# A change to a kernel

A Trainium2 kernel in raw Bass. Each change is traced through the code before it is run; then its result is given, and at the end why.

## The inputs

From the reference program:

~~~python
kernel_name = 'mk_vit_tower_d1_tok_img256_r4_cb7ea9'
~~~

The reference program's inputs, by name, type and shape:

~~~text
x: float32 [4, 64, 128, 64]
L0_tok_W: float32 [64, 1152]
L0_attn_wq: float32 [64, 64]
L0_attn_wk: float32 [64, 64]
L0_attn_wv: float32 [64, 64]
L0_attn_wa: float32 [64, 128]
L0_attn_wg: float32 [64, 64]
L0_attn_wo: float32 [64, 64]
L0_attn_gn_weight: float32 [64]
L0_attn_gn_bias: float32 [64]
L0_attn_bias: float32 [64]
L0_ffn_gate_w: float32 [64, 8]
L0_ffn_gate_b: float32 [8]
L0_ffn_W1: float32 [8, 64, 128]
L0_ffn_b1: float32 [8, 128]
L0_ffn_W2: float32 [8, 128, 64]
L0_ffn_b2: float32 [8, 64]
~~~

## The kernel

This version passes the check below. Parts that the changes do not touch are left out, as marked.

~~~python
from contextlib import ExitStack
import concourse.bass as bass
from concourse import mybir
ALU = mybir.AluOpType
ACT = mybir.ActivationFunctionType
F32 = mybir.dt.float32
F32R = mybir.dt.float32r
BF16 = mybir.dt.bfloat16
AX_X = mybir.AxisListType.X
B, C, T, V = 4, 64, 128, 64
WIN, HOP = 16, 8
NF = WIN // 2 + 1
G = 2 * NF
NWIN = T // HOP
D = 64
E, H = 8, 128
EPS = 1e-5
P = 128
DLO = 4
DHI = D // DLO
NG = 8
NCH = 2 * B
CH = 512
PAIRS = E // 2
WARM = 14
RS = 2
def vit_layer(nc, x, W, wg, wo, gn_bias, attn_bias, gate_w, gate_b, W1, b1, W2, b2, dft, ident, center, rank, sel, out):
    ctx = ExitStack()
    with ctx:
        def sb(name, shape, dt=F32):
            return ctx.enter_context(nc.sbuf_tensor(name, shape, dt))
        def sem(name):
            return ctx.enter_context(nc.semaphore(name))
        x_sb = [sb(f"x_{par}", [P, NWIN + 1, 4, V]) for par in range(2)]
        warm = sb("warm", [P, 512], BF16)
        w_rows = sb("w_rows", [DLO * G, DHI, 2, C])
        dft_sb = sb("dft_sb", [DLO * G, DLO * WIN])
        w_eff = sb("w_eff", [P, 2, 4, D])
        ident_sb = sb("ident_sb", [P, P])
        center_sb = sb("center_sb", [P, P])
        wg_bd = sb("wg_bd", [P, P])
        wgc_bd = sb("wgc_bd", [P, P])
        wo_bd = sb("wo_bd", [P, P])
        gnb = sb("gnb", [P, 1])
        bias_b = sb("bias_b", [P, D])
        gate_b_b = sb("gate_b_b", [P, E])
        rank_b = sb("rank_b", [P, E])
        gw_raw = sb("gw_raw", [P, E])
        gw_r = sb("gw_r", [P, RS * E], F32R)
        w1_raw = sb("w1_raw", [P, E, H])
        w1_hi = sb("w1_hi", [P, E, H], F32R)
        w1_lo = sb("w1_lo", [P, E, H], F32R)
        w2_sb = sb("w2_sb", [P, E, D])
        b1_sb = sb("b1_sb", [P, E])
        b2_sb = sb("b2_sb", [P, PAIRS])
# ... lines 56 to 69 left out
        h2_all = sb("h2_all", [P, NCH * 4, D])
# ... lines 71 to 80 left out
        act_sb = sb("act_sb", [P, 4, CH])
        cwb_sb = sb("cwb_sb", [P, 2, CH])
        yw_sb = sb("yw_sb", [P, 2, CH])
        acc_sb = sb("acc_sb", [P, CH])
        fin_sb = sb("fin_sb", [P, CH])
        y_sb = sb("y_sb", [P, 4, D])
        o_sb = sb("o_sb", [P, 4, D])
        bank = [ctx.enter_context(nc.psum_tensor(f"bank{i}", [P, 512], F32)) for i in range(8)]
        HT_PS, HP_PS, GP_PS, ST_PS, WO_PS, LG_PS = (bank[i] for i in (0, 1, 2, 3, 4, 7))
        XT_PS = [bank[5], bank[6]]
        GATE_PS = [GP_PS] * 3 + [bank[6]]
        A_EARLY, A_LATE = [bank[0], bank[1], bank[0], bank[1]], [bank[4], bank[5], bank[0], bank[1]]
        CT_PS = [bank[5] if c < 4 else bank[7] for c in range(NCH)]
        CB_PS, Y_PS, OT_EARLY, OT_LATE = bank[2], [bank[3], bank[6]], bank[4], bank[7]
        x_first = sem("x_first")
        x_ld = [sem(f"x_ld_{par}") for par in range(2)]
        w_ld, id_ld, wg_ld, wo_ld, vec_ld, w1_ld, w2_ld, sel_ld = (
            sem(n) for n in "w_ld id_ld wg_ld wo_ld vec_ld w1_ld w2_ld sel_ld".split())
        warm_set, zeroed, w_twice = sem("warm_set"), sem("zeroed"), sem("w_twice")
        weff_mm, weff_ready, wgc_mm, wgc_ready = (sem(n) for n in "weff_mm weff_ready wgc_mm wgc_ready".split())
        wo_ready, gw_ready, w1_ready, sel_ready = (sem(n) for n in "wo_ready gw_ready w1_ready sel_ready".split())
        tok_done, hT_ready, hp_done, hg_done, h_ready, var1, rstd1, g_ready, tanh_done = (
            sem(n) for n in "tok_done hT_ready hp_done hg_done h_ready var1 rstd1 g_ready tanh_done".split())
        s_ready, st_done, sT_ready, wo_done, hb_ready, h2_ready, var2, rstd2, xn_ready, xh_ready, xl_ready = (
            sem(n) for n in "s_ready st_done sT_ready wo_done hb_ready h2_ready var2 rstd2 xn_ready xh_ready xl_ready".split())
        xt_done, xT_ready, lg_done, z_ready, exp_done, cw_ready, ct_done, cwT_ready = (
            sem(n) for n in "xt_done xT_ready lg_done z_ready exp_done cw_ready ct_done cwT_ready".split())
        mm1_done, gelu_done, cb_done, cwb_ready, mm2_done, weighted, added, ot_done, y1_done, y_ready, out_st = (
            sem(n) for n in "mm1_done gelu_done cb_done cwb_ready mm2_done weighted added ot_done y1_done y_ready out_st".split())
        dve_step = sem("dve_step")
        def grp(ap):
            return ap.rearrange("p (j h d) -> p j h d", j=4, h=2)
        def is_first(c):
            return isinstance(c, int) and c == 0
        def move_w_eff(copy, half):
            rows = slice(64 * half, 64 * half + 64)
            for hop in range(2):
                p0 = HOP * hop + 4 * half
                for n, b in enumerate((HP_PS, GP_PS)):
                    src = b[rows, :].rearrange("c (h l p) -> c p l h", l=DLO, p=WIN)[:, p0:p0 + 4, :, :]
                    dst = w_eff[rows, hop, :, :].rearrange("c s (l m h) -> c s l m h", l=DLO, m=2)[:, :, :, n, :]
                    copy(dst, src).then_inc(weff_ready, 1)
        block = ctx.enter_context(nc.Block())
        @block.sync
        def _(sp):
            xv = x.rearrange("b c (m h s) v -> b h c m s v", h=2, s=4)
            def load_edge(b, done):
                for half in range(2):
                    sp.dma_start(x_sb[b % 2][64 * half:64 * half + 64, NWIN, :, :],
                                 x[b, :, T - 1:T, :].to_broadcast([C, 4, V])).then_inc(done, 16)
            def load_x(b, steps, done):
                for half in range(2):
                    sp.dma_start(x_sb[b % 2][64 * half:64 * half + 64, 0:NWIN, steps, :], xv[b, half, :, :, steps, :]
                                 ).then_inc(done, 16)
            wv = W.rearrange("(l h) (g c) -> l g h c", l=DLO, c=C)
            for l in (0, 2):
                sp.dma_start(w_rows[G * l:G * l + G, :, 0, :], wv[l]).then_inc(w_ld, 16)
            load_x(0, slice(0, 2), x_first)
            load_edge(0, x_first)
            load_x(0, slice(2, 4), x_ld[0])
            sp.wait_ge(zeroed, 2)
            for hi in range(2):
                sp.dma_start(wo_bd[64 * hi:64 * hi + 64, 64 * hi:64 * hi + 64], wo).then_inc(wo_ld, 16)
                sp.dma_start(gnb[64 * hi:64 * hi + 64, :], gn_bias.rearrange("(d o) -> d o", o=1)).then_inc(wo_ld, 16)
            load_x(1, slice(0, 4), x_ld[1])
            load_edge(1, x_ld[1])
            sp.dma_start(bias_b[:, :], attn_bias.rearrange("(o d) -> o d", o=1).to_broadcast([P, D])).then_inc(vec_ld, 16)
            sp.dma_start(gate_b_b[:, :], gate_b.rearrange("(o e) -> o e", o=1).to_broadcast([P, E])).then_inc(vec_ld, 16)
            sp.dma_start(rank_b[:, :], rank.to_broadcast([P, E])).then_inc(vec_ld, 16)
            sp.dma_start(b1_sb[:, :], b1.rearrange("e h -> h e"), allow_slow_non_contiguous=True).then_inc(vec_ld, 16)
            b2v = b2.rearrange("(k i) d -> i d k", i=2)
            for i in range(2):
                sp.dma_start(gw_raw[64 * i:64 * i + 64, :], gate_w).then_inc(vec_ld, 16)
                sp.dma_start(b2_sb[64 * i:64 * i + 64, :], b2v[i], allow_slow_non_contiguous=True).then_inc(vec_ld, 16)
            for hi in range(2):
                sp.dma_start(w1_raw[64 * hi:64 * hi + 64, :, :], W1.rearrange("e d h -> d e h")).then_inc(w1_ld, 16)
            for b in (2, 3):
                sp.wait_ge(tok_done, b - 1)
                load_x(b, slice(0, 4), x_ld[b % 2])
                load_edge(b, x_ld[b % 2])
                if b == 2:
                    sp.dma_start(sel_f[:, :, :], sel).then_inc(sel_ld, 16)
                    sp.dma_start(w2_sb[:, :, :], W2.rearrange("e h d -> h e d")).then_inc(w2_ld, 16)
            ov = out.rearrange("b (v h k j) d -> b h k v (j d)", h=2, k=2, j=4)
            with sp.Fori(0, B) as b:
                for hi in range(2):
                    sp.wait_ge(y_ready, 2 * b + hi + 1)
                    for j4 in range(2):
                        sp.dma_start(ov[b, hi, j4, :, :], o_sb[64 * j4:64 * j4 + 64, :, :].rearrange("v j d -> v (j d)")
                                     ).then_inc(out_st, 16)
            sp.wait_ge(out_st, 32 * NCH)
        @block.gpsimd
        def _(pool):
            for t in (wg_bd, wo_bd):
                nc.gpsimd.memset(t[:, :], 0.0).then_inc(zeroed, 1)
            nc.gpsimd.memset(expo[:, :], -0.5).then_inc(zeroed, 1)
            nc.gpsimd.memset(sel_sb[:, :, :].bitcast(F32), 0.0).then_inc(zeroed, 1)
            nc.gpsimd.memset(cwT_all[:, :].bitcast(F32), 0.0).then_inc(zeroed, 1)
            pool.wait_ge(zeroed, 3)
            pool.wait_ge(vec_ld, 16 * 8)
            def add_bias(b):
                pool.wait_ge(h_ready, b + 1)
                if b:
                    pool.wait_ge(h2_ready, b)
                nc.gpsimd.tensor_tensor(hb_sb[:, :, :], h_sb[:, :, :], bias_b[:, None, :].to_broadcast([P, NG, D]),
                                        ALU.add).then_inc(hb_ready, 1)
            def rsqrt(sm, ready, done, b):
                pool.wait_ge(ready, b + 1)
                nc.gpsimd.tensor_tensor(sm[:, 5, :], sm[:, 4, :], expo[:, :], ALU.pow).then_inc(done, 1)
            def low_part(b):
                pool.wait_ge(xn_ready, b + 1)
                pool.wait_ge(xh_ready, b + 1)
                nc.gpsimd.tensor_tensor(split_sb[:, :, 1, :], xn_sb[:, :, :], split_sb[:, :, 0, :], ALU.subtract
                                        ).then_inc(xl_ready, 1)
            def accumulate(c, k):
                pool.wait_ge(weighted, PAIRS * c + k + 1)
                dst = acc_sb if k < PAIRS - 1 else fin_sb
                if k > 1:
                    pool.wait_ge(added, 3 * c + k - 1)
                if k == PAIRS - 1 and not is_first(c):
                    pool.wait_ge(ot_done, c)
                nc.gpsimd.tensor_tensor(dst[:, :], yw_sb[:, k % 2, :], acc_sb[:, :], ALU.add).then_inc(added, 1)
            for b in range(3):
                if b:
                    rsqrt(sm2, var2, rstd2, b - 1)
                rsqrt(sm1, var1, rstd1, b)
                if b:
                    low_part(b - 1)
                add_bias(b)
            rsqrt(sm1, var1, rstd1, 3)
            rsqrt(sm2, var2, rstd2, 2)
            add_bias(3)
            accumulate(0, 1)
            low_part(2)
            accumulate(0, 2)
            accumulate(0, 3)
            rsqrt(sm2, var2, rstd2, 3)
            accumulate(1, 1)
            accumulate(1, 2)
            low_part(3)
            accumulate(1, 3)
            for c in range(2, 4):
                for k in range(1, PAIRS):
                    accumulate(c, k)
            with pool.Fori(4, NCH) as c:
                for k in range(1, PAIRS):
                    accumulate(c, k)
        @block.scalar
        def _(act):
            act.dma_start(dft_sb[:, :], dft).then_inc(w_ld, 16)
            wv = W.rearrange("(l h) (g c) -> l g h c", l=DLO, c=C)
            for l in (1, 3):
                act.dma_start(w_rows[G * l:G * l + G, :, 0, :], wv[l]).then_inc(w_ld, 16)
            act.dma_start(center_sb[:, :], center).then_inc(wg_ld, 16)
            act.wait_ge(zeroed, 3)
            for hi in range(2):
                act.dma_start(wg_bd[64 * hi:64 * hi + 64, 64 * hi:64 * hi + 64], wg).then_inc(wg_ld, 16)
            act.dma_start(ident_sb[:, :], ident).then_inc(id_ld, 16)
            act.wait_ge(weff_mm, 1)
            move_w_eff(nc.scalar.copy, 1)
            def evac_hT(b):
                act.wait_ge(tok_done, b + 1)
                if b:
                    act.wait_ge(hg_done, b)
                nc.scalar.activation(hT_sb[:, :], HT_PS[:, :], ACT.Copy).then_inc(hT_ready, 1)
            def evac_h(b):
                act.wait_ge(hp_done, b + 1)
                if b:
                    act.wait_ge(var1, b)
                    act.wait_ge(hb_ready, b)
                nc.scalar.activation(h_sb[:, :, :].rearrange("p g d -> p (g d)"), HP_PS[:, :], ACT.Copy).then_inc(h_ready, 1)
            def tanh(b):
                act.wait_ge(g_ready, b + 1)
                if b:
                    act.wait_ge(s_ready, b)
                nc.scalar.activation(th_sb[:, :], g_sb[:, :], ACT.Tanh, scale=0.5).then_inc(tanh_done, 1)
            def evac_sT(b):
                act.wait_ge(st_done, b + 1)
                if b:
                    act.wait_ge(wo_done, b)
                nc.scalar.activation(sT_sb[:, :], (WO_PS if b == 3 else ST_PS)[:, :], ACT.Copy).then_inc(sT_ready, 1)
            def high_part(b):
                act.wait_ge(xn_ready, b + 1)
                if b:
                    act.wait_ge(xt_done, 2 * b)
                nc.scalar.activation(split_sb[:, :, 0, :].bitcast(F32R), xn_sb[:, :, :], ACT.Copy).then_inc(xh_ready, 1)
            def evac_xT(b, half):
                act.wait_ge(xt_done, 2 * b + half + 1)
                c = 2 * b + half
                nc.scalar.activation(xT_all[:, c * CH:(c + 1) * CH], XT_PS[0 if b >= 2 else half][:, :], ACT.Copy
                                     ).then_inc(xT_ready, 1)
            def exp(g0, n, count):
                act.wait_ge(z_ready, count)
                nc.scalar.activation(lz[:, 2, g0:g0 + n, :], lz[:, 1, g0:g0 + n, :], ACT.Exp).then_inc(exp_done, 1)
            def evac_cwT(c):
                act.wait_ge(ct_done, c + 1)
                if c == 0:
                    act.wait_ge(zeroed, 5)
                nc.scalar.activation(cwT_all[0:RS * E, c * CH:(c + 1) * CH], CT_PS[c][0:RS * E, :], ACT.Copy
                                     ).then_inc(cwT_ready, 1)
            def moe(c, k, A):
                p = PAIRS * c + k
                for i in range(2):
                    e = 2 * k + i
                    act.wait_ge(mm1_done, E * c + e + 1)
                    if i == 0 and not (is_first(c) and k < 2):
                        act.wait_ge(mm2_done, p - 1)
                    nc.scalar.activation(act_sb[:, e % 4, :], A[e % 4][:, :], ACT.Gelu, bias=b1_sb[:, e:e + 1]
                                         ).then_inc(gelu_done, 1)
                act.wait_ge(cb_done, p + 1)
                if not (is_first(c) and k < 2):
                    act.wait_ge(weighted, p - 1)
                nc.scalar.activation(cwb_sb[:, k % 2, :], CB_PS[:, :], ACT.Copy).then_inc(cwb_ready, 1)
            evac_hT(0)
            for b in range(3):
                evac_h(b)
                if b:
                    high_part(b - 1)
                if b == 2:
                    exp(0, NG, 1)
                tanh(b)
                if b:
                    evac_hT(b + 1)
                    evac_sT(b)
                    evac_xT(b - 1, 0)
                    evac_xT(b - 1, 1)
                else:
                    evac_sT(b)
                    evac_hT(b + 1)
            evac_h(3)
            exp(NG, NG, 2)
            act.wait_ge(vec_ld, 16 * 8)
            nc.scalar.activation(table_sb[:, :], b1_sb[:, 0:1], ACT.Gelu)
            evac_cwT(0)
            moe(0, 0, A_EARLY)
            evac_cwT(1)
            moe(0, 1, A_EARLY)
            tanh(3)
            moe(0, 2, A_EARLY)
            evac_sT(3)
            high_part(2)
            moe(0, 3, A_EARLY)
            evac_xT(2, 0)
            moe(1, 0, A_EARLY)
            moe(1, 1, A_EARLY)
            evac_xT(2, 1)
            moe(1, 2, A_EARLY)
            moe(1, 3, A_EARLY)
            evac_cwT(2)
            high_part(3)
            moe(2, 0, A_EARLY)
            evac_cwT(3)
            moe(2, 1, A_EARLY)
            evac_xT(3, 0)
            moe(2, 2, A_EARLY)
            evac_xT(3, 1)
            moe(2, 3, A_EARLY)
            moe(3, 0, A_LATE)
            exp(0, 2 * NG, 3)
            moe(3, 1, A_LATE)
            moe(3, 2, A_LATE)
            moe(3, 3, A_LATE)
            evac_cwT(4)
            moe(4, 0, A_LATE)
            evac_cwT(5)
            moe(4, 1, A_LATE)
            evac_cwT(6)
            moe(4, 2, A_LATE)
            moe(4, 3, A_LATE)
            evac_cwT(7)
# ... lines 351 to 354 left out
        def _(dve):
            steps = [0]
            def link(ins):
                steps[0] += 1
                ins.then_inc(dve_step, 1)
                dve.wait_ge(dve_step, steps[0])
            nc.vector.memset(warm[:, :], 0.0).then_inc(warm_set, 1)
# ... lines 362 to 367 left out
            dve.wait_ge(wo_ld, 16 * 4)
            nc.vector.tensor_scalar(wo_bd[:, :], wo_bd[:, :], gnb[:, 0:1], 0.5, ALU.mult, ALU.mult).then_inc(wo_ready, 1)
            def prep_gate():
                dve.wait_ge(vec_ld, 16 * 8)
                link(nc.vector.tensor_copy(gw_r[:, 0:E], gw_raw[:, :]))
                nc.vector.tensor_tensor(gw_r[:, E:2 * E], gw_raw[:, :], gw_r[:, 0:E].bitcast(F32), ALU.subtract
                                        ).then_inc(gw_ready, 1)
            def prep_w1(part):
                es = slice(4 * part, 4 * part + 4)
                dve.wait_ge(w1_ld, 32)
                link(nc.vector.tensor_copy(w1_hi[:, es, :], w1_raw[:, es, :]))
                nc.vector.tensor_tensor(w1_lo[:, es, :], w1_raw[:, es, :], w1_hi[:, es, :].bitcast(F32), ALU.subtract
                                        ).then_inc(w1_ready, 1)
            def prep_sel():
                dve.wait_ge(sel_ld, 16)
                dve.wait_ge(zeroed, 4)
                nc.vector.tensor_copy(sel_sb[0:RS * E, :, :], sel_f[:, :, :]).then_inc(sel_ready, 1)
            def variance(src, st, sm, done, mean):
                for g in range(NG):
                    nc.vector.bn_stats(st[:, g, :], src[:, g, :]).then_inc(dve_step, 1)
                steps[0] += NG
                dve.wait_ge(dve_step, steps[0])
                me, m2e, mo, m2o = (st[:, :, k] for k in (1, 2, 4, 5))
                nc.vector.tensor_tensor(sm[:, 1, :], m2e, m2o, ALU.add).then_inc(dve_step, 1)
                if mean:
                    nc.vector.tensor_tensor(sm[:, 2, :], me, mo, ALU.add).then_inc(dve_step, 1)
                nc.vector.tensor_tensor(sm[:, 0, :], me, mo, ALU.subtract).then_inc(dve_step, 1)
                steps[0] += 3 if mean else 2
                dve.wait_ge(dve_step, steps[0])
                link(nc.vector.tensor_tensor(sm[:, 3, :], sm[:, 0, :], sm[:, 0, :], ALU.mult))
                link(nc.vector.scalar_tensor_tensor(sm[:, 0, :], sm[:, 3, :], D / 4.0, sm[:, 1, :], ALU.mult, ALU.add))
                nc.vector.tensor_scalar(sm[:, 4, :], sm[:, 0, :], 1.0 / D, EPS, ALU.mult, ALU.add).then_inc(done, 1)
                if mean:
                    nc.vector.tensor_scalar(sm[:, 3, :], sm[:, 2, :], 0.5, None, ALU.mult).then_inc(dve_step, 1)
                    steps[0] += 1
            def ln1_stats(b):
                dve.wait_ge(h_ready, b + 1)
                variance(h_sb, st1, sm1, var1, False)
            def scale_g(b):
                dve.wait_ge(rstd1, b + 1)
                dve.wait_ge(hg_done, b + 1)
                nc.vector.tensor_tensor(g_sb[:, :].rearrange("p (g d) -> p g d", g=NG),
                                        GATE_PS[b][:, :].rearrange("p (g d) -> p g d", g=NG),
                                        sm1[:, 5, :, None].to_broadcast([P, NG, D]), ALU.mult).then_inc(g_ready, 1)
            def silu(b):
                dve.wait_ge(tanh_done, b + 1)
                if b:
                    dve.wait_ge(st_done, b)
                nc.vector.scalar_tensor_tensor(s_sb[:, :], th_sb[:, :], 1.0, g_sb[:, :], ALU.add, ALU.mult
                                               ).then_inc(s_ready, 1)
            def residual(b):
                dve.wait_ge(wo_done, b + 1)
                dve.wait_ge(hb_ready, b + 1)
                nc.vector.tensor_tensor(h2_all[:, 8 * b:8 * b + 8, :].rearrange("p (h j) d -> p j h d", h=2),
                                        grp(WO_PS[:, :]), grp(hb_sb[:, :, :].rearrange("p g d -> p (g d)")),
                                        ALU.add).then_inc(h2_ready, 1)
            def ln2_stats(b):
                dve.wait_ge(h2_ready, b + 1)
                variance(h2_all[:, 8 * b:8 * b + 8, :], st2, sm2, var2, True)
            def ln2_center(b):
                dve.wait_ge(dve_step, steps[0])
                link(nc.vector.tensor_tensor(xc_sb[:, :, :], h2_all[:, 8 * b:8 * b + 8, :],
                                             sm2[:, 3, :, None].to_broadcast([P, NG, D]), ALU.subtract))
            def ln2_scale(b):
                dve.wait_ge(rstd2, b + 1)
                if b:
                    dve.wait_ge(xh_ready, b)
                    dve.wait_ge(xl_ready, b)
                nc.vector.tensor_tensor(xn_sb[:, :, :], xc_sb[:, :, :], sm2[:, 5, :, None].to_broadcast([P, NG, D]),
                                        ALU.mult).then_inc(xn_ready, 1)
            def logits(g0, n, count):
                dve.wait_ge(lg_done, count)
                lg = LG_PS[:, 16 * g0:16 * (g0 + n)].rearrange("p (g k e) -> p g k e", g=n, k=2)
                gs, bc = slice(g0, g0 + n), [P, n, E]
                link(nc.vector.tensor_tensor(lz[:, 0, gs, :], lg[:, :, 0, :], gate_b_b[:, None, :].to_broadcast(bc), ALU.add))
                link(nc.vector.tensor_tensor(lz[:, 3, gs, :], lg[:, :, 1, :], lz[:, 0, gs, :], ALU.add))
                link(nc.vector.tensor_reduce(lm[:, 0, gs], lz[:, 3, gs, :], AX_X, ALU.max))
                nc.vector.tensor_tensor(lz[:, 1, gs, :], lz[:, 3, gs, :], lm[:, 0, gs, None].to_broadcast(bc),
                                        ALU.subtract).then_inc(z_ready, 1)
            def route_first(g0, n, count):
                gs, bc = slice(g0, g0 + n), [P, n, E]
                z, ex, key, hot1 = (lz[:, k, gs, :] for k in (1, 2, 3, 4))
                dve.wait_ge(z_ready, count)
                link(nc.vector.scalar_tensor_tensor(key, z, 0.0, rank_b[:, None, :].to_broadcast(bc), ALU.is_equal, ALU.mult))
                link(nc.vector.tensor_reduce(lm[:, 3, gs], key, AX_X, ALU.max))
                link(nc.vector.tensor_tensor(hot1, key, lm[:, 3, gs, None].to_broadcast(bc), ALU.is_equal))
                dve.wait_ge(exp_done, count)
                link(nc.vector.tensor_reduce(lm[:, 1, gs], ex, AX_X, ALU.add))
                link(nc.vector.reciprocal(lm[:, 2, gs], lm[:, 1, gs]))
            def route_second(g0, n):
                gs, bc = slice(g0, g0 + n), [P, n, E]
                ex, key, hot1, rest = (lz[:, k, gs, :] for k in (2, 3, 4, 5))
                link(nc.vector.scalar_tensor_tensor(rest, hot1, -2.0, ex, ALU.mult, ALU.add))
                link(nc.vector.tensor_reduce(lm[:, 4, gs], rest, AX_X, ALU.max))
                link(nc.vector.tensor_tensor(key, rest, lm[:, 4, gs, None].to_broadcast(bc), ALU.is_equal))
                link(nc.vector.tensor_tensor(key, key, rank_b[:, None, :].to_broadcast(bc), ALU.mult))
                link(nc.vector.tensor_reduce(lm[:, 5, gs], key, AX_X, ALU.max))
                link(nc.vector.tensor_tensor(rest, key, lm[:, 5, gs, None].to_broadcast(bc), ALU.is_equal))
            def route_weights(g0, n, ct):
                gs, bc = slice(g0, g0 + n), [P, n, E]
                ex, key, hot1, hot2 = (lz[:, k, gs, :] for k in (2, 3, 4, 5))
                link(nc.vector.tensor_tensor(key, hot1, hot2, ALU.add))
                link(nc.vector.tensor_tensor(key, ex, key, ALU.mult))
                link(nc.vector.tensor_tensor(cw[:, gs, :], key, lm[:, 2, gs, None].to_broadcast(bc), ALU.mult))
                if ct:
                    dve.wait_ge(ct_done, ct)
                link(nc.vector.tensor_copy(cw_sp[:, gs, 0, :].bitcast(F32R), cw[:, gs, :]))
                nc.vector.tensor_tensor(cw_sp[:, gs, 1, :], cw[:, gs, :], cw_sp[:, gs, 0, :], ALU.subtract
                                        ).then_inc(cw_ready, 1)
            def weigh(c, k):
                p = PAIRS * c + k
                dve.wait_ge(mm2_done, p + 1)
                dve.wait_ge(cwb_ready, p + 1)
                if k == 0:
                    if not is_first(c):
                        dve.wait_ge(added, 3 * c)
                elif not (is_first(c) and k < 3):
                    if k == 3:
                        dve.wait_ge(added, 3 * c + 1)
                    else:
                        dve.wait_ge(added, 3 * c)
                nc.vector.scalar_tensor_tensor((acc_sb[:, :] if k == 0 else yw_sb[:, k % 2, :]), Y_PS[k % 2][:, :],
                                               b2_sb[:, k:k + 1], cwb_sb[:, k % 2, :], ALU.add, ALU.mult
                                               ).then_inc(weighted, 1)
            def finish(c, OT_PS):
                dve.wait_ge(ot_done, c + 1)
                ot = OT_PS[:, :].rearrange("p (j k d) -> p j k d", j=4, k=2)
                nc.vector.tensor_tensor(y_sb[:, :, :], ot[:, :, 0, :], h2_all[:, bass.ts(c, 4), :], ALU.add
                                        ).then_inc(y1_done, 1)
                dve.wait_ge(y1_done, c + 1)
                if not is_first(c):
                    dve.wait_ge(out_st, 32 * c)
                nc.vector.tensor_tensor(o_sb[:, :, :], ot[:, :, 1, :], y_sb[:, :, :], ALU.add).then_inc(y_ready, 1)
            for b in range(3):
                if b:
# ... lines 503 to 529 left out
            ln2_center(2)
            weigh(0, 1)
            ln2_scale(2)
            weigh(0, 2)
            route_first(NG, NG, 2)
            weigh(0, 3)
            route_second(NG, NG)
            residual(3)
            weigh(1, 0)
            ln2_stats(3)
            weigh(1, 1)
            route_weights(NG, NG, 2)
            weigh(1, 2)
            finish(0, OT_EARLY)
            ln2_center(3)
            ln2_scale(3)
            weigh(1, 3)
            weigh(2, 0)
            weigh(2, 1)
            weigh(2, 2)
            finish(1, OT_EARLY)
            logits(0, 2 * NG, 4)
            weigh(2, 3)
            weigh(3, 0)
            route_first(0, NG, 3)
            weigh(3, 1)
            route_second(0, NG)
            weigh(3, 2)
            route_weights(0, NG, 4)
            finish(2, OT_LATE)
            weigh(3, 3)
            route_first(NG, NG, 3)
            route_second(NG, NG)
            weigh(4, 0)
            route_weights(NG, NG, 4)
            weigh(4, 1)
            weigh(4, 2)
            finish(3, OT_LATE)
            weigh(4, 3)
            with dve.Fori(5, NCH) as c:
                weigh(c, 0)
                weigh(c, 1)
                weigh(c, 2)
                finish(c - 1, OT_LATE)
                weigh(c, 3)
            finish(NCH - 1, OT_LATE)
        @block.tensor
        def _(pe):
            mm = nc.tensor.matmul
            pe.wait_ge(warm_set, 1)
            def keep_warm(n, size=512):
                for _ in range(n):
                    mm(bank[7][:, 0:size], warm[:, 0:P], warm[:, 0:size], start=True, stop=True, skip_group_check=True)
            keep_warm(WARM)
            pe.wait_ge(w_ld, 16 * (DLO + 1))
            pe.wait_ge(w_twice, 1)
            for h in range(DHI):
                ins = mm((HP_PS, GP_PS)[h // 8][:, 64 * (h % 8):64 * (h % 8) + 64],
                         w_rows[:, h, :, :].rearrange("k r c -> k (r c)"), dft_sb[:, :],
                         start=h % 8 == 0, stop=h % 8 == 7, skip_group_check=True)
                if h < DHI - 1:
                    keep_warm(1, 128)
            ins.then_inc(weff_mm, 1)
            pe.wait_ge(wg_ld, 16 * 3)
            mm(ST_PS[:, 0:P], center_sb[:, :], wg_bd[:, :], start=True, stop=True).then_inc(wgc_mm, 1)
            def tokenize(b, steps=range(4)):
                if b == 0:
# ... lines 597 to 609 left out
                if steps[-1] == 3:
                    ins.then_inc(tok_done, 1)
            def h_and_gate(b):
                pe.wait_ge(hT_ready, b + 1)
                if b:
                    pe.wait_ge(h_ready, b)
                    pe.wait_ge(g_ready, b)
                if b == 3:
                    pe.wait_ge(xT_ready, 4)
                for jj in range(4):
                    ins = nc.tensor.transpose(HP_PS[:, P * jj:P * jj + P], hT_sb[:, P * jj:P * jj + P], ident_sb[:, :])
                ins.then_inc(hp_done, 1)
                for jj in range(4):
                    ins = mm(GATE_PS[b][:, P * jj:P * jj + P], hT_sb[:, P * jj:P * jj + P], wgc_bd[:, :],
                             start=jj == 0, stop=jj == 3, skip_group_check=True)
                ins.then_inc(hg_done, 1)
            def transpose_s(b):
                pe.wait_ge(s_ready, b + 1)
                if b:
                    pe.wait_ge(sT_ready, b)
                if b == 3:
                    pe.wait_ge(h2_ready, 3)
                for jj in range(4):
                    ins = nc.tensor.transpose((WO_PS if b == 3 else ST_PS)[:, P * jj:P * jj + P],
                                              s_sb[:, P * jj:P * jj + P], ident_sb[:, :])
                ins.then_inc(st_done, 1)
            def project_o(b):
                pe.wait_ge(sT_ready, b + 1)
                if b:
                    pe.wait_ge(h2_ready, b)
                for jj in range(4):
                    ins = mm(WO_PS[:, P * jj:P * jj + P], sT_sb[:, P * jj:P * jj + P], wo_bd[:, :],
                             start=jj == 0, stop=jj == 3, skip_group_check=True)
                ins.then_inc(wo_done, 1)
            def transpose_x(b, half):
                pe.wait_ge(xl_ready, b + 1)
                pe.wait_ge(xh_ready, b + 1)
                if b >= 2:
                    pe.wait_ge(xT_ready, 2 * b + half)
                    pe.wait_ge(cwT_ready, 2 * b - 2)
                elif b:
                    pe.wait_ge(xT_ready, half + 1)
                for j in range(4):
                    ins = nc.tensor.transpose(XT_PS[0 if b >= 2 else half][:, P * j:P * j + P],
                                              split_sb[:, 4 * half + j, :, :].rearrange("p k d -> p (k d)"), ident_sb[:, :])
                ins.then_inc(xt_done, 1)
            def gate_logits(b):
                pe.wait_ge(xT_ready, 2 * b + 2)
                if b:
                    pe.wait_ge(z_ready, min(b, 2))
                for g in range(NG):
                    t, o = (NG * b + g) * P, 16 * (NG * (b % 2) + g)
                    ins = mm(LG_PS[:, o:o + 16], xT_all[:, t:t + P], gw_r[:, :],
                             start=g == 0, stop=g == NG - 1, skip_group_check=True)
                ins.then_inc(lg_done, 1)
            def transpose_cw(c):
                pe.wait_ge(cw_ready, c // 2 + 1)
                if c < 4:
                    pe.wait_ge(xT_ready, (4, 4, 6, 6)[c])
                else:
                    pe.wait_ge(y_ready, (3, 3, 3, 4)[c - 4])
                if c:
                    pe.wait_ge(cwT_ready, c)
                g0 = (0, 4, 8, 12, 0, 4, 8, 12)[c]
                for j in range(4):
                    ins = nc.tensor.transpose(CT_PS[c][0:RS * E, P * j:P * j + P],
                                              cw_sp[:, g0 + j, :, :].rearrange("p k e -> p (k e)"), ident_sb[:, :])
                ins.then_inc(ct_done, 1)
            def hidden(c, e, A):
                n = E * c + e
                if is_first(c) and e < 2:
                    if e == 0:
                        pe.wait_ge(hT_ready, B)
                        pe.wait_ge(h_ready, B)
                        pe.wait_ge(w1_ready, 2)
                else:
                    pe.wait_ge(gelu_done, n - (1 if A is A_EARLY else 3))
                if isinstance(c, int) and c == 3 and e == 0:
                    pe.wait_ge(y_ready, 2)
                    pe.wait_ge(xT_ready, NCH)
                xs = xT_all[:, bass.ts(c, CH)]
                mm(A[e % 4][:, :], w1_hi[:, e, :], xs, start=True, stop=False)
                mm(A[e % 4][:, :], w1_lo[:, e, :], xs, start=False, stop=True).then_inc(mm1_done, 1)
            def broadcast(c, k):
                p = PAIRS * c + k
                if is_first(c) and k == 0:
                    pe.wait_ge(g_ready, 3)
                    pe.wait_ge(sel_ready, 1)
                else:
                    pe.wait_ge(cwb_ready, p)
                if k == 0:
                    pe.wait_ge(cwT_ready, c + 1 if isinstance(c, int) else NCH)
                mm(CB_PS[:, :], sel_sb[:, k, :], cwT_all[:, bass.ts(c, CH)], start=True, stop=True).then_inc(cb_done, 1)
            def project_pair(c, k):
                p = PAIRS * c + k
                if is_first(c) and k < 2:
                    if k == 0:
                        pe.wait_ge(w2_ld, 16)
                        pe.wait_ge(sT_ready, 3)
                        pe.wait_ge(xT_ready, 4)
                    else:
                        pe.wait_ge(g_ready, B)
                else:
                    pe.wait_ge(weighted, p - 1)
                pe.wait_ge(gelu_done, 2 * p + 2)
                for i in range(2):
                    e = 2 * k + i
                    ins = mm(Y_PS[k % 2][64 * i:64 * i + 64, :], w2_sb[:, e, :], act_sb[:, e % 4, :], start=True, stop=True)
                ins.then_inc(mm2_done, 1)
            def transpose_out(c, OT_PS):
                pe.wait_ge(added, 3 * c + 3)
                if is_first(c):
                    pe.wait_ge(h2_ready, B)
                else:
                    pe.wait_ge(y_ready, c)
                if isinstance(c, int):
                    if c == 2:
                        pe.wait_ge(z_ready, 3)
                    elif c == 3:
                        pe.wait_ge(cwT_ready, 7)
                for jj in range(4):
                    ins = nc.tensor.transpose(OT_PS[:, P * jj:P * jj + P], fin_sb[:, P * jj:P * jj + P], ident_sb[:, :])
                ins.then_inc(ot_done, 1)
            def moe(c, k, A):
                hidden(c, 2 * k, A)
                hidden(c, 2 * k + 1, A)
                broadcast(c, k)
                if k:
                    project_pair(c, k - 1)
                elif not is_first(c):
                    project_pair(c - 1, PAIRS - 1)
# ... lines 741 to 743 left out
            pe.wait_ge(wgc_ready, 1)
            pe.wait_ge(id_ld, 16)
            h_and_gate(0)
            tokenize(1, range(0, 3))
            transpose_s(0)
            tokenize(1, range(3, 4))
            pe.wait_ge(wo_ready, 1)
            project_o(0)
            for b in (1, 2):
                h_and_gate(b)
                tokenize(b + 1)
                transpose_s(b)
                transpose_x(b - 1, 0)
                transpose_x(b - 1, 1)
                project_o(b)
                if b == 1:
                    pe.wait_ge(gw_ready, 1)
                gate_logits(b - 1)
            h_and_gate(3)
            transpose_cw(0)
            moe(0, 0, A_EARLY)
            transpose_cw(1)
            moe(0, 1, A_EARLY)
            moe(0, 2, A_EARLY)
            transpose_s(3)
            moe(0, 3, A_EARLY)
            transpose_x(2, 0)
            moe(1, 0, A_EARLY)
            project_o(3)
            moe(1, 1, A_EARLY)
            transpose_x(2, 1)
            moe(1, 2, A_EARLY)
            transpose_out(0, OT_EARLY)
            moe(1, 3, A_EARLY)
            transpose_cw(2)
            gate_logits(2)
            moe(2, 0, A_EARLY)
            transpose_cw(3)
            moe(2, 1, A_EARLY)
            transpose_x(3, 0)
            moe(2, 2, A_EARLY)
            transpose_out(1, OT_EARLY)
            transpose_x(3, 1)
            moe(2, 3, A_EARLY)
            gate_logits(3)
            moe(3, 0, A_LATE)
            moe(3, 1, A_LATE)
            moe(3, 2, A_LATE)
            transpose_out(2, OT_LATE)
            moe(3, 3, A_LATE)
            transpose_cw(4)
            moe(4, 0, A_LATE)
            transpose_cw(5)
            moe(4, 1, A_LATE)
            transpose_cw(6)
            moe(4, 2, A_LATE)
            transpose_out(3, OT_LATE)
            moe(4, 3, A_LATE)
            transpose_cw(7)
            with pe.Fori(5, NCH) as c:
                moe(c, 0, A_LATE)
                moe(c, 1, A_LATE)
                moe(c, 2, A_LATE)
                transpose_out(c - 1, OT_LATE)
                moe(c, 3, A_LATE)
            project_pair(NCH - 1, PAIRS - 1)
            transpose_out(NCH - 1, OT_LATE)
_INS = {"x": "x", "W": "L0_tok_W", "wg": "L0_attn_wg", "wo": "L0_attn_wo", "gn_bias": "L0_attn_gn_bias",
        "attn_bias": "L0_attn_bias", "gate_w": "L0_ffn_gate_w", "gate_b": "L0_ffn_gate_b", "W1": "L0_ffn_W1",
        "b1": "L0_ffn_b1", "W2": "L0_ffn_W2", "b2": "L0_ffn_b2"}
def _constants(np):
    f, p = np.arange(NF)[:, None], np.arange(WIN)[None, :]
    angle = 2.0 * np.pi * ((f * p) % WIN) / WIN
    table = np.concatenate([np.cos(angle), -np.sin(angle)]) / np.sqrt(WIN)
    half = np.eye(2)
    return {
        "dft": np.kron(np.eye(DLO), table).astype(np.float32),
        "ident": np.eye(P, dtype=np.float32),
        "center": np.kron(half, np.eye(D) - 1.0 / D).astype(np.float32),
        "rank": (E - np.arange(E, dtype=np.float32))[None, :],
        "sel": np.tile(np.repeat(np.eye(E, dtype=np.float32), D, axis=1).reshape(E, PAIRS, P), (RS, 1, 1)),
    }
def kernel(**inputs):
# ... lines 827 to 833 left out
    for name, a in data.items():
        arrays[f"in_{name}"] = a
        args[name] = nc.dram_tensor(f"in_{name}", a.shape, mybir.dt.from_np(a.dtype), kind="ExternalInput").ap()
    out = nc.dram_tensor("out", (B, V * NWIN, D), F32, kind="ExternalOutput").ap()
# ... lines 838 to 841 left out
~~~

## The check

Each version is built for the chip and then run in the instruction-level simulator with its race detector on. The run must end, and the outputs must be finite and agree with the reference within bounds. A version can fail by a data race, a semaphore race, a deadlock, NaN or inf, wrong values, a read of memory that it has not written, or a refusal by the build. The simulator fills memory that was never written with NaN and refuses most reads of bytes that still belong to an earlier tile.

## Change 1, to the kernel above

~~~diff
--- before.py
+++ after.py
@@ -37,6 +37,7 @@
         dft_sb = sb("dft_sb", [DLO * G, DLO * WIN])
         w_eff = sb("w_eff", [P, 2, 4, D])
         ident_sb = sb("ident_sb", [P, P])
+        fold_sb = sb("fold_sb", [P, D])
         center_sb = sb("center_sb", [P, P])
         wg_bd = sb("wg_bd", [P, P])
         wgc_bd = sb("wgc_bd", [P, P])
@@ -91,6 +92,7 @@
         GATE_PS = [GP_PS] * 3 + [bank[6]]
         A_EARLY, A_LATE = [bank[0], bank[1], bank[0], bank[1]], [bank[4], bank[5], bank[0], bank[1]]
         CT_PS = [bank[5] if c < 4 else bank[7] for c in range(NCH)]
+        FOLD_PS = [bank[7], bank[4]]
         CB_PS, Y_PS, OT_EARLY, OT_LATE = bank[2], [bank[3], bank[6]], bank[4], bank[7]
         x_first = sem("x_first")
         x_ld = [sem(f"x_ld_{par}") for par in range(2)]
@@ -107,6 +109,7 @@
             sem(n) for n in "xt_done xT_ready lg_done z_ready exp_done cw_ready ct_done cwT_ready".split())
         mm1_done, gelu_done, cb_done, cwb_ready, mm2_done, weighted, added, ot_done, y1_done, y_ready, out_st = (
             sem(n) for n in "mm1_done gelu_done cb_done cwb_ready mm2_done weighted added ot_done y1_done y_ready out_st".split())
+        fold_ready, last_mm2, last_weighted, folded = (sem(n) for n in "fold_ready last_mm2 last_weighted folded".split())
         dve_step = sem("dve_step")
         def grp(ap):
             return ap.rearrange("p (j h d) -> p j h d", j=4, h=2)
@@ -161,14 +164,18 @@
                 if b == 2:
                     sp.dma_start(sel_f[:, :, :], sel).then_inc(sel_ld, 16)
                     sp.dma_start(w2_sb[:, :, :], W2.rearrange("e h d -> h e d")).then_inc(w2_ld, 16)
-            ov = out.rearrange("b (v h k j) d -> b h k v (j d)", h=2, k=2, j=4)
-            with sp.Fori(0, B) as b:
+            ov = out.rearrange("b (v h k j) d -> b h k v j d", h=2, k=2, j=4)
+            def store(b, hi, ready, js=slice(0, 4)):
+                sp.wait_ge(y_ready, ready)
+                for j4 in range(2):
+                    sp.dma_start(ov[b, hi, j4, :, js, :], o_sb[64 * j4:64 * j4 + 64, js, :]).then_inc(out_st, 16)
+            with sp.Fori(0, B - 1) as b:
                 for hi in range(2):
-                    sp.wait_ge(y_ready, 2 * b + hi + 1)
-                    for j4 in range(2):
-                        sp.dma_start(ov[b, hi, j4, :, :], o_sb[64 * j4:64 * j4 + 64, :, :].rearrange("v j d -> v (j d)")
-                                     ).then_inc(out_st, 16)
-            sp.wait_ge(out_st, 32 * NCH)
+                    store(b, hi, 2 * b + hi + 1)
+            store(B - 1, 0, NCH - 1)
+            store(B - 1, 1, NCH, slice(0, 2))
+            store(B - 1, 1, NCH + 1, slice(2, 4))
+            sp.wait_ge(out_st, 32 * (NCH + 1))
         @block.gpsimd
         def _(pool):
             for t in (wg_bd, wo_bd):
@@ -177,6 +184,8 @@
             nc.gpsimd.memset(sel_sb[:, :, :].bitcast(F32), 0.0).then_inc(zeroed, 1)
             nc.gpsimd.memset(cwT_all[:, :].bitcast(F32), 0.0).then_inc(zeroed, 1)
             pool.wait_ge(zeroed, 3)
+            pool.wait_ge(id_ld, 16)
+            nc.gpsimd.tensor_tensor(fold_sb[:, :], ident_sb[:, 0:D], ident_sb[:, D:P], ALU.add).then_inc(fold_ready, 1)
             pool.wait_ge(vec_ld, 16 * 8)
             def add_bias(b):
                 pool.wait_ge(h_ready, b + 1)
@@ -222,8 +231,11 @@
             for c in range(2, 4):
                 for k in range(1, PAIRS):
                     accumulate(c, k)
-            with pool.Fori(4, NCH) as c:
-                for k in range(1, PAIRS):
+            for k in range(1, PAIRS - 1):
+                accumulate(4, k)
+            with pool.Fori(5, NCH) as c:
+                accumulate(c - 1, PAIRS - 1)
+                for k in range(1, PAIRS - 1):
                     accumulate(c, k)
         @block.scalar
         def _(act):
@@ -307,34 +319,34 @@
                 else:
                     evac_sT(b)
                     evac_hT(b + 1)
+            evac_cwT(0)
             evac_h(3)
             exp(NG, NG, 2)
             act.wait_ge(vec_ld, 16 * 8)
             nc.scalar.activation(table_sb[:, :], b1_sb[:, 0:1], ACT.Gelu)
-            evac_cwT(0)
             moe(0, 0, A_EARLY)
             evac_cwT(1)
             moe(0, 1, A_EARLY)
             tanh(3)
             moe(0, 2, A_EARLY)
             evac_sT(3)
+            moe(0, 3, A_EARLY)
             high_part(2)
-            moe(0, 3, A_EARLY)
+            moe(1, 0, A_EARLY)
             evac_xT(2, 0)
-            moe(1, 0, A_EARLY)
             moe(1, 1, A_EARLY)
             evac_xT(2, 1)
             moe(1, 2, A_EARLY)
             moe(1, 3, A_EARLY)
             evac_cwT(2)
+            moe(2, 0, A_EARLY)
             high_part(3)
-            moe(2, 0, A_EARLY)
-            evac_cwT(3)
             moe(2, 1, A_EARLY)
             evac_xT(3, 0)
             moe(2, 2, A_EARLY)
             evac_xT(3, 1)
             moe(2, 3, A_EARLY)
+            evac_cwT(3)
             moe(3, 0, A_LATE)
             exp(0, 2 * NG, 3)
             moe(3, 1, A_LATE)
@@ -539,40 +551,51 @@
             ln2_stats(3)
             weigh(1, 1)
             route_weights(NG, NG, 2)
+            finish(0, OT_EARLY)
             weigh(1, 2)
-            finish(0, OT_EARLY)
             ln2_center(3)
             ln2_scale(3)
             weigh(1, 3)
             weigh(2, 0)
             weigh(2, 1)
+            finish(1, OT_EARLY)
             weigh(2, 2)
-            finish(1, OT_EARLY)
             logits(0, 2 * NG, 4)
             weigh(2, 3)
+            route_first(0, NG, 3)
             weigh(3, 0)
-            route_first(0, NG, 3)
-            weigh(3, 1)
             route_second(0, NG)
-            weigh(3, 2)
             route_weights(0, NG, 4)
             finish(2, OT_LATE)
+            weigh(3, 1)
+            route_first(NG, NG, 3)
+            weigh(3, 2)
+            route_second(NG, NG)
             weigh(3, 3)
-            route_first(NG, NG, 3)
-            route_second(NG, NG)
+            route_weights(NG, NG, 4)
             weigh(4, 0)
-            route_weights(NG, NG, 4)
             weigh(4, 1)
+            finish(3, OT_LATE)
             weigh(4, 2)
-            finish(3, OT_LATE)
-            weigh(4, 3)
             with dve.Fori(5, NCH) as c:
+                weigh(c - 1, 3)
                 weigh(c, 0)
                 weigh(c, 1)
+                finish(c - 1, OT_LATE)
                 weigh(c, 2)
-                finish(c - 1, OT_LATE)
-                weigh(c, 3)
-            finish(NCH - 1, OT_LATE)
+            dve.wait_ge(cwb_ready, PAIRS * NCH)
+            for half in range(2):
+                cols = slice(256 * half, 256 * half + 256)
+                dve.wait_ge(last_mm2, half + 1)
+                nc.vector.scalar_tensor_tensor(yw_sb[:, 1, cols], Y_PS[1][:, cols], b2_sb[:, PAIRS - 1:PAIRS],
+                                               cwb_sb[:, 1, cols], ALU.add, ALU.mult).then_inc(last_weighted, 1)
+            dve.wait_ge(out_st, 32 * (NCH - 1))
+            for half in range(2):
+                js = slice(2 * half, 2 * half + 2)
+                dve.wait_ge(folded, half + 1)
+                nc.vector.tensor_tensor(o_sb[:, js, :], FOLD_PS[half][:, 0:2 * D].rearrange("p (j d) -> p j d", j=2),
+                                        h2_all[:, 4 * (NCH - 1) + 2 * half:4 * (NCH - 1) + 2 * half + 2, :], ALU.add
+                                        ).then_inc(y_ready, 1)
         @block.tensor
         def _(pe):
             mm = nc.tensor.matmul
@@ -646,7 +669,7 @@
                 pe.wait_ge(xh_ready, b + 1)
                 if b >= 2:
                     pe.wait_ge(xT_ready, 2 * b + half)
-                    pe.wait_ge(cwT_ready, 2 * b - 2)
+                    pe.wait_ge(cwT_ready, b)
                 elif b:
                     pe.wait_ge(xT_ready, half + 1)
                 for j in range(4):
@@ -665,7 +688,7 @@
             def transpose_cw(c):
                 pe.wait_ge(cw_ready, c // 2 + 1)
                 if c < 4:
-                    pe.wait_ge(xT_ready, (4, 4, 6, 6)[c])
+                    pe.wait_ge(xT_ready, (4, 4, 6, 8)[c])
                 else:
                     pe.wait_ge(y_ready, (3, 3, 3, 4)[c - 4])
                 if c:
@@ -686,7 +709,7 @@
                     pe.wait_ge(gelu_done, n - (1 if A is A_EARLY else 3))
                 if isinstance(c, int) and c == 3 and e == 0:
                     pe.wait_ge(y_ready, 2)
-                    pe.wait_ge(xT_ready, NCH)
+                    pe.wait_ge(cwT_ready, 4)
                 xs = xT_all[:, bass.ts(c, CH)]
                 mm(A[e % 4][:, :], w1_hi[:, e, :], xs, start=True, stop=False)
                 mm(A[e % 4][:, :], w1_lo[:, e, :], xs, start=False, stop=True).then_inc(mm1_done, 1)
@@ -759,16 +782,16 @@
                 if b == 1:
                     pe.wait_ge(gw_ready, 1)
                 gate_logits(b - 1)
+            transpose_cw(0)
             h_and_gate(3)
-            transpose_cw(0)
             moe(0, 0, A_EARLY)
             transpose_cw(1)
             moe(0, 1, A_EARLY)
             moe(0, 2, A_EARLY)
             transpose_s(3)
             moe(0, 3, A_EARLY)
+            moe(1, 0, A_EARLY)
             transpose_x(2, 0)
-            moe(1, 0, A_EARLY)
             project_o(3)
             moe(1, 1, A_EARLY)
             transpose_x(2, 1)
@@ -778,18 +801,18 @@
             transpose_cw(2)
             gate_logits(2)
             moe(2, 0, A_EARLY)
-            transpose_cw(3)
             moe(2, 1, A_EARLY)
             transpose_x(3, 0)
             moe(2, 2, A_EARLY)
             transpose_out(1, OT_EARLY)
             transpose_x(3, 1)
             moe(2, 3, A_EARLY)
+            transpose_cw(3)
             gate_logits(3)
             moe(3, 0, A_LATE)
             moe(3, 1, A_LATE)
+            transpose_out(2, OT_LATE)
             moe(3, 2, A_LATE)
-            transpose_out(2, OT_LATE)
             moe(3, 3, A_LATE)
             transpose_cw(4)
             moe(4, 0, A_LATE)
@@ -806,8 +829,28 @@
                 moe(c, 2, A_LATE)
                 transpose_out(c - 1, OT_LATE)
                 moe(c, 3, A_LATE)
-            project_pair(NCH - 1, PAIRS - 1)
-            transpose_out(NCH - 1, OT_LATE)
+            pe.wait_ge(weighted, PAIRS * NCH - 2)
+            pe.wait_ge(gelu_done, E * NCH)
+            for half in range(2):
+                cols = slice(256 * half, 256 * half + 256)
+                for i in range(2):
+                    e = E - 2 + i
+                    ins = mm(Y_PS[1][64 * i:64 * i + 64, cols], w2_sb[:, e, :], act_sb[:, e % 4, cols],
+                             start=half == 0, stop=half == 1, skip_group_check=True)
+                ins.then_inc(last_mm2, 1)
+            pe.wait_ge(fold_ready, 1)
+            pe.wait_ge(y_ready, NCH - 1)
+            pe.wait_ge(added, 3 * NCH - 1)
+            def fold(half, src, first):
+                for j in range(2):
+                    ins = mm(FOLD_PS[half][:, D * j:D * j + D], src[:, 256 * half + P * j:256 * half + P * j + P],
+                             fold_sb[:, :], start=first and j == 0, stop=not first and j == 1, skip_group_check=True)
+                return ins
+            for half in range(2):
+                fold(half, acc_sb, True)
+            for half in range(2):
+                pe.wait_ge(last_weighted, half + 1)
+                fold(half, yw_sb[:, 1, :], False).then_inc(folded, 1)
 _INS = {"x": "x", "W": "L0_tok_W", "wg": "L0_attn_wg", "wo": "L0_attn_wo", "gn_bias": "L0_attn_gn_bias",
         "attn_bias": "L0_attn_bias", "gate_w": "L0_ffn_gate_w", "gate_b": "L0_ffn_gate_b", "W1": "L0_ffn_W1",
         "b1": "L0_ffn_b1", "W2": "L0_ffn_W2", "b2": "L0_ffn_b2"}
~~~

### Trace

1. Hunks in order.
- New `fold_sb` [128, 64] fp32, 256 bytes per partition.
- `FOLD_PS = [bank[7], bank[4]]`.
- Semaphores `fold_ready`, `last_mm2`, `last_weighted`, `folded`.
- SP: `ov` keeps j and d apart; chunk 7 is stored in two j halves; final `out_st` is 32 * 9.
- Pool: builds `fold_sb`; the loop is rotated and `accumulate(7, 3)` dropped.
- ACT: `evac_cwT(0)`, `high_part(2)`, `high_part(3)`, `evac_xT(2, 0)`, `evac_cwT(3)` moved.
- DVE: finishes and routing moved earlier; loop rotated; last `weigh` and `finish` written by hand in halves.
- PE: `cwT_ready` wait becomes `b`; `transpose_cw(3)` waits for `xT_ready` 8; `hidden(3, 0)` waits for `cwT_ready` 4; calls moved; a hand-written tail.

2. SP. Chunks 0 to 5 give 6 * 32 = 192, chunk 6 gives 32, and chunk 7 gives 32 + 32, so 288 = 32 * 9. `y_ready` reaches 7 through `finish(6)`, then 8 and 9 from the two adds. The store of `js` 0:2 reads other `o_sb` bytes than the second add writes. `dve.wait_ge(out_st, 32 * (NCH - 1))` is 224, and chunk 7's stores cannot issue before `y_ready` 8, so only chunks 0 to 6 can fill it. This closes.

3. `fold_sb`. Pool waits for `id_ld` 16, whose DMA ACT issues after `zeroed` 3; Pool's memsets come earlier, so there is no cycle. The operands are all in SBUF, legal for Pool. PE waits for `fold_ready` 1 before reading it.

4. Early `evac_cwT(0)` and `transpose_cw(0)`. PE writes bank 5 after `xT_ready` 4, so both earlier uses are evacuated. Could this deadlock? ACT now needs `cw_ready` 1 before `evac_h(3)`. The DVE call that makes it is in lines 503 to 529, left out; if `ln1_stats(3)` stood before it, a cycle would follow. That remains open.

5. Bank 5 in the middle. `transpose_x(2, ·)` waits for `cwT_ready` 2. `transpose_cw(2)` waits for `xT_ready` 6. `transpose_x(3, 0)` waits for `cwT_ready` 3 and `xT_ready` 6. `transpose_cw(3)` waits for `xT_ready` 8. `hidden(3, 1)` writes bank 5 after `hidden(3, 0)` has waited for `cwT_ready` 4. Every handover is ordered.

6. Do the moved calls lock up?
- `high_part(2)` after `moe(0, 3)`: that moe needs `weighted` 2 and `mm2_done` 2, both without `low_part(2)`. Then `weigh(0, 3)` needs `added` 1, which precedes `low_part(2)`.
- `high_part(3)` after `moe(2, 0)`: `weigh(2, 0)` needs `added` 6, so `low_part(3)`, so `xh_ready` 4, so ACT's `moe(2, 0)`. That moe needs `weighted` 7, which is `weigh(1, 2)`, earlier on DVE.
- `finish(0)` before `weigh(1, 2)`: `transpose_out(0)` follows PE's `moe(1, 2)`, whose `project_pair(1, 1)` needs `weighted` 4.
- `finish(1)` before `weigh(2, 2)`: `project_pair(2, 1)` needs `weighted` 8.
- `route_first(0, NG, 3)` before `weigh(3, 0)`: `exp_done` 3 needs ACT's `moe(3, 0)`, which needs `weighted` 11 and `mm2_done` 11; both come earlier.
- `finish(2)` before `weigh(3, 1)`: `transpose_out(2)` follows PE's `moe(3, 1)`, needing `weighted` 11 and `cwb_ready` 13.
None of these forms a cycle.

7. Rotated loops. For c = 5, DVE runs `weigh(4, 3)`, `weigh(5, 0)`, `weigh(5, 1)`, `finish(4)`, `weigh(5, 2)`. `transpose_out(4)` needs `added` 15, which Pool's `accumulate(4, 3)` makes from `weighted` 20, given by `weigh(4, 3)`. PE's `project_pair(5, 1)` (p = 21) needs `weighted` 20. For c = 7 the loop ends with `weigh(7, 2)`, `weighted` 31. Pool ends at `added` 23 = 3 * 8 - 1, the value PE awaits. These counts agree.

8. Tail, `yw_sb`. The removed `weigh(7, 3)` contained, for k = 3, `dve.wait_ge(added, 3 * c + 1)`, that is 22: Pool's `accumulate(7, 1)` must have read `yw_sb[:, 1, :]` before it is overwritten. The replacement waits only for `cwb_ready` 32 and `last_mm2` 1 or 2, then writes `yw_sb[:, 1, cols]`. Does another chain supply `added` 22?
- DVE's own last `added` wait is in `weigh(7, 2)`: k = 2 gives 3 * 7 = 21, which is `accumulate(6, 3)`.
- `cwb_ready` 32: ACT's `moe(7, 3)` waits for `weighted` 30, `mm2_done` 30 and `cb_done` 32, none made by Pool.
- `last_mm2`: PE waits for `weighted` 30 and `gelu_done` 64 first; its wait for `added` 23 comes after those matmuls.
- `finish(6)`: `ot_done` 7 carries `added` 21 only.
Pool's `accumulate(7, 1)` starts on `weighted` 30 and reads `yw_sb[:, 1, :]`. Nothing orders that read before DVE's write of the same bytes. In time Pool may well be done, but the order is not expressed.

9. Tail, bank 6. PE issues half 0 into `Y_PS[1][.., 0:256]`, increments `last_mm2`, and goes straight on to half 1 in columns 256:512 of the same bank and partitions. DVE starts reading half 0 on `last_mm2` 1. No wait holds half 1 back. The Trainium skill's PSUM page states that a TensorE write and a VectorE access to one bank and 32-partition quadrant collide even at disjoint columns. Half 1 consists of two fp32 matmuls issued at once, so the overlap is expected. The values would be sound otherwise: `start` at half 0 clears the bits of the whole bank in each quadrant pair, so half 1 overwrites.

10. Fold. Bank 7 is free after `y_ready` 7, and bank 4's last user is covered by `gelu_done` 64. `fold` starts on j = 0 only, j = 1 finds clear bits, and the `yw_sb` pass accumulates. DVE reads bank 7 after `folded` 1 while PE writes bank 4, so the two do not meet. `acc_sb` is read after `added` 23, as needed.

11. Ranking. Steps 8 and 9 both give unordered accesses in the tail: the lost `added` 22 wait on `yw_sb[:, 1]`, and the PE write against the DVE read in bank 6. Both follow from printed lines on every schedule. The possible deadlock of step 4 depends on unseen lines and has no support. The forecast is a data race.

Verdict before the run: it fails with a data race (chance of passing: 7 in 100).

### Result

The version failed with a data race.

~~~text
PsumBankConflict: PSUM bank conflict (core 0): DVE READ(bank6) and the earlier PE WRITE(bank6) both use PSUM bank 6, partitions 0-31, and nothing orders them: the earlier instruction is PE instruction #526 and engine DVE is only synchronized with PE instructions through #525.
Prior Instruction I-1935 :  PE Matmult out=[dt.float32@bank6_set+256:[[512, 64], [1, 256]]] in=[dt.float32@act_sb_set+1280:[[2048, 128], [1, 256]], dt.float32@w2_sb_set+384:[[512, 128], [1, 64]]] start_tensor_calc=False stop_tensor_calc=True tile_size=(128, 64) tile_position=(0, 0) 
Current Instruction I-1152 : DVE TensorScalarPtr wait:S[last_mm2]>=1 out=[dt.float32@yw_sb_set+512:[[1024, 128], [1, 256]]] in=[dt.float32@bank6_set:[[512, 128], [1, 256]], dt.float32@b2_sb_set+3:[[4, 128], [1, 1]], dt.float32@cwb_sb_set+512:[[1024, 128], [1, 256]]] op0=AluOpType.add reverse0=False op1=AluOpType.mult reverse1=False apply_transpose=False is_tensor_scalar_addr=False is_scalar_tensor_tensor=True is_tensor_tensor_scan=False negate_second_output=False  update:S[last_weighted]++1
~~~

## Trying a fix

Step 9 found it: PE #526 is half 1's first matmul, writing `bank6_set+256`, while DVE I-1152 reads columns 0:256 after `last_mm2` 1, which covers PE only through #525. Half 1 needs a separate bank. Step 8's missing `added` 22 wait on `yw_sb[:, 1, :]` needs restoring too.

~~~diff
--- before.py
+++ after.py
@@ -94,4 +94,5 @@
         CT_PS = [bank[5] if c < 4 else bank[7] for c in range(NCH)]
         FOLD_PS = [bank[7], bank[4]]
+        LAST_PS = [bank[6], bank[5]]
         CB_PS, Y_PS, OT_EARLY, OT_LATE = bank[2], [bank[3], bank[6]], bank[4], bank[7]
         x_first = sem("x_first")
@@ -585,8 +586,9 @@
                 weigh(c, 2)
             dve.wait_ge(cwb_ready, PAIRS * NCH)
+            dve.wait_ge(added, 3 * NCH - 2)
             for half in range(2):
                 cols = slice(256 * half, 256 * half + 256)
                 dve.wait_ge(last_mm2, half + 1)
-                nc.vector.scalar_tensor_tensor(yw_sb[:, 1, cols], Y_PS[1][:, cols], b2_sb[:, PAIRS - 1:PAIRS],
+                nc.vector.scalar_tensor_tensor(yw_sb[:, 1, cols], LAST_PS[half][:, cols], b2_sb[:, PAIRS - 1:PAIRS],
                                                cwb_sb[:, 1, cols], ALU.add, ALU.mult).then_inc(last_weighted, 1)
             dve.wait_ge(out_st, 32 * (NCH - 1))
@@ -836,6 +838,6 @@
                 for i in range(2):
                     e = E - 2 + i
-                    ins = mm(Y_PS[1][64 * i:64 * i + 64, cols], w2_sb[:, e, :], act_sb[:, e % 4, cols],
-                             start=half == 0, stop=half == 1, skip_group_check=True)
+                    ins = mm(LAST_PS[half][64 * i:64 * i + 64, cols], w2_sb[:, e, :], act_sb[:, e % 4, cols],
+                             start=True, stop=True, skip_group_check=True)
                 ins.then_inc(last_mm2, 1)
             pe.wait_ge(fold_ready, 1)
~~~

Half 1 now goes to bank 5, whose last reader, a Gelu of chunk 7, is covered by `gelu_done` 64, so DVE reads bank 6 alone. Each half starts its own group because bank 5 holds set bits. `added` 22 comes from `accumulate(7, 1)`, fed by `weighted` 30, which DVE gave earlier, so no cycle arises. The fold banks 7 and 4 stay separate. The remaining risk is a later fault in the fold or stores that this stop hid; the counts there agree. Chance of passing: 88 in 100.

The patched version passed the check.

The run confirms that the two edits together pass the check; the version was not run on a chip. The patch cures the reported conflict and keeps DVE's half 0 work free to overlap PE's half 1, giving up nothing of the change. "Half 1 needs a separate bank" is too strong: waiting for `last_mm2` 2 before both reads would also order them, without that overlap. The `added` 22 wait was not tested alone.

## Why change 1 failed

The message's rule agrees with the Trainium skill's PSUM page: two engines may not use one bank and 32-partition quadrant together, whatever the columns. Before the change, `weigh(7, 3)` waited for `mm2_done` 32, raised after both whole-width matmuls, and for `added` 22, raised after Pool's read.

A chip would be harmed by an overlap in the bank: the skill records `PSUM_COLLISION` and mostly wrong data for the colliding reader.

The trace in hindsight. The forecast of a data race was right. Step 9 decided it and holds. Step 8 also holds: it found the `added` wait that the patched version restores as 22, though the message does not show that fault and no run tested it alone. Step 4 left a deadlock open on left-out lines; the patched version keeps those moves and ends, so that doubt is settled for the check.

To carry over. When a final step is split into column halves so that VectorE can start on the first, check that TensorE's second half goes to another PSUM bank, or that a wait keeps its write and VectorE's read apart. Check also that each order given by a wait of the replaced call is still given by some wait in the hand-written tail or before it.
